# A change to a kernel

A Trainium2 kernel in raw Bass for eight cores. Each change is traced through the code before it is run; then its result is given, and at the end why.

## The reference

~~~python
import numpy as np
import jax
import jax.numpy as jnp
def _softmax(x, axis=-1):
    return jax.nn.softmax(x, axis=axis)
def _gelu(x):
    return jax.nn.gelu(x, approximate=True)
def _silu(x):
    return jax.nn.silu(x)
def _sigmoid(x):
    return jax.nn.sigmoid(x)
def _layernorm(x, axis=-1, eps=1e-5):
    m = jnp.mean(x, axis=axis, keepdims=True)
    v = jnp.var(x, axis=axis, keepdims=True)
    return (x - m) / jnp.sqrt(v + eps)
def _scatter_add(tgt, idx, src, axis=0):
    return tgt.at[idx].add(src)
def _segment_sum(src, seg, n):
    return jax.ops.segment_sum(src, seg, n)
kernel_name = 'mk_prb_d1_jaxref_1024_58c630'
def setup_inputs(seed: int = 0):
    np.random.seed(seed)
    _w = jnp.asarray
    def _L0_attn_setup():
        import math
        import jax, jax.numpy as jnp
        import numpy as np
        N_HEADS = 16
        D_EMBED = 1024
        key = jax.random.key(seed)
        ks = jax.random.split(key, 5)
        b, l, d = (2, 2048, D_EMBED)
        return {'x': jax.random.normal(ks[0], (b, l, d), dtype=jnp.float32), 'w_in': jax.random.normal(ks[1], (3 * d, d), dtype=jnp.float32) * 0.02, 'b_in': jax.random.normal(ks[2], (3 * d,), dtype=jnp.float32) * 0.02, 'w_out': jax.random.normal(ks[3], (d, d), dtype=jnp.float32) * 0.02, 'b_out': jax.random.normal(ks[4], (d,), dtype=jnp.float32) * 0.02}
    _L0_attn_in = _L0_attn_setup()
    def _L0_ffn_setup():
        import jax, jax.numpy as jnp
        import numpy as np
        TOP_K = 2
        key = jax.random.key(seed)
        ks = jax.random.split(key, 6)
        B, T, H, E, F = (2, 2048, 1024, 8, 4096)
        s = 0.02
        return {'hidden_states': jax.random.normal(ks[0], (B, T, H), dtype=jnp.float32), 'router_w': jax.random.normal(ks[1], (E, H), dtype=jnp.float32) * s, 'w1': jax.random.normal(ks[2], (E, F, H), dtype=jnp.float32) * s, 'b1': jax.random.normal(ks[3], (E, F), dtype=jnp.float32) * s, 'w2': jax.random.normal(ks[4], (E, H, F), dtype=jnp.float32) * s, 'b2': jax.random.normal(ks[5], (E, H), dtype=jnp.float32) * s}
    _L0_ffn_in = _L0_ffn_setup()
    _d = {
        "L0_attn_x": _L0_attn_in["x"],
        "L0_attn_w_in": _L0_attn_in["w_in"],
        "L0_attn_b_in": _L0_attn_in["b_in"],
        "L0_attn_w_out": _L0_attn_in["w_out"],
        "L0_attn_b_out": _L0_attn_in["b_out"],
        "L0_ffn_router_w": _L0_ffn_in["router_w"],
        "L0_ffn_w1": _L0_ffn_in["w1"],
        "L0_ffn_b1": _L0_ffn_in["b1"],
        "L0_ffn_w2": _L0_ffn_in["w2"],
        "L0_ffn_b2": _L0_ffn_in["b2"],
    }
    _x0 = _d["L0_attn_x"]
    _d["L0_attn_x"] = jax.random.normal(jax.random.fold_in(jax.random.key(seed), 1), (8, 2048, 1024), dtype=_x0.dtype)
    del _x0
    return _d
def reference(L0_attn_x, L0_attn_w_in, L0_attn_b_in, L0_attn_w_out, L0_attn_b_out, L0_ffn_router_w, L0_ffn_w1, L0_ffn_b1, L0_ffn_w2, L0_ffn_b2):
    def _L0_attn_ref(x, w_in, b_in, w_out, b_out):
        import math
        import jax, jax.numpy as jnp
        import numpy as np
        N_HEADS = 16
        D_EMBED = 1024
        b, l, d = x.shape
        h = N_HEADS
        scale = 1.0 / math.sqrt(d // h)
        x_proj = (x @ w_in.T + b_in).reshape(b, l, h, -1)
        q, k, v = jnp.split(x_proj, 3, axis=-1)
        att = jnp.einsum('blhd,bmhd->blmh', q, k) * scale
        att = jax.nn.softmax(att, axis=2)
        opt = jnp.einsum('blmh,blhd->blhd', att, v).reshape(b, l, d)
        return opt @ w_out.T + b_out
    def _L0_ffn_ref(hidden_states, router_w, w1, b1, w2, b2):
        import jax, jax.numpy as jnp
        import numpy as np
        TOP_K = 2
        x = hidden_states
        router_logits = jnp.einsum('bth,eh->bte', x, router_w)
        topk_values, topk_indices = jax.lax.top_k(router_logits, TOP_K)
        topk_weights = jax.nn.softmax(topk_values.astype(jnp.float32), axis=-1).astype(x.dtype)
        h1 = jnp.einsum('bth,efh->btef', x, w1) + b1
        h1 = jax.nn.gelu(h1, approximate=False)
        expert_outputs = jnp.einsum('btef,ehf->bteh', h1, w2) + b2
        gather_idx = topk_indices[..., None]
        topk_expert_outputs = jnp.take_along_axis(expert_outputs, gather_idx, axis=2)
        mixed_output = jnp.sum(topk_expert_outputs * topk_weights[..., None], axis=2)
        return mixed_output
    x = L0_attn_x
    xn = _layernorm(x, axis=-1)
    x = x + _L0_attn_ref(xn, L0_attn_w_in, L0_attn_b_in, L0_attn_w_out, L0_attn_b_out) + _L0_ffn_ref(xn, L0_ffn_router_w, L0_ffn_w1, L0_ffn_b1, L0_ffn_w2, L0_ffn_b2)
    return x
~~~

## The kernel

This version passes the check below. Parts that the changes do not touch are left out, as marked.

~~~python
import numpy as np
import concourse.bass as bass
import concourse.bacc as bacc
import concourse.mybir as mybir
from concourse.bass_utils import run_bass_kernel_spmd
F32 = mybir.dt.float32
BF16 = mybir.dt.bfloat16
I32 = mybir.dt.int32
AF = mybir.ActivationFunctionType
ALU = mybir.AluOpType
AX = mybir.AxisListType.X
ds = bass.ds
T = 2048
D = 1024
NH = 16
E = 8
F = 4096
ND = 8
NC = 32
NTT = 16
NS = 2 * T
NW = 16
CAP = 456
TAIL = CAP - 256
NXT = NW * 2 + NW * TAIL // 128
NT = 32
NB = 7
HB = NB * 128
HC = HB + NS + CAP
EPS = 1e-5
NOROW = 1 << 20
GROUPS = [list(range(6, 19)), list(range(19, 32)), list(range(0, 6)) + list(range(32, 39))]
PIECES = [(6, 13), (13, 19), (19, 26), (26, 32), (0, 6), (32, 39)]
STORE_ORDER = [4, 0, 1, 2, 3, 5]
def visit_rounds():
    def threes(head):
        starts = list(range(head, NC, 3))
        return ([list(range(head))] if head else []) + [list(range(i, min(i + 3, NC))) for i in starts]
    todo = [threes(1), threes(2), threes(0)]
    return [(g, todo[g][i]) for i in range(len(todo[0])) for g in ((0, 2, 1) if i == len(todo[2]) - 1 else (0, 1, 2))
            if i < len(todo[g])]
ROUNDS = visit_rounds()
def tile_order():
    order, ready, k = [], [], 0
    for g in range(NW):
        order += [2 * g, 2 * g + 1]
        while k < NXT - 2 * NW and k * 128 < (g + 1) * TAIL:
            order.append(2 * NW + k)
            k += 1
        ready.append(len(order))
    return order, ready
XORDER, XREADY = tile_order()
def placed_by(q):
    if q == 5:
        return NW
    return min(NW, E + (PIECES[q][1] * 128 - 1) // (CAP // 2 + 1))
def pieces_from(w):
    return [q for q, (a, b) in enumerate(PIECES[:5]) if w * CAP <= a * 128 < (w + 1) * CAP]
WPOS = [8196 + g * CAP * 4 for g in range(13)] + [2724 + g * CAP * 4 for g in range(3)]
HST1 = 0
HW0 = 31908
LN_ACT = (0, 2, 3, 5, 6, 8, 9, 11, 13)
def tiles_of_x(g):
    if g >= 13:
        return []
    a, b = WPOS[g] - 16384, WPOS[g] + CAP * 4 - 16384
    return [t for t in range(NTT) if a < (t + 1) * 1024 and t * 1024 < b]
def tile_parts(i):
    if i < 2 * NW:
        return [(i // 2, i % 2 * 128, 0, 128)]
    r0, parts = (i - 2 * NW) * 128, []
    for g in range(r0 // TAIL, (r0 + 127) // TAIL + 1):
        a, b = max(r0, g * TAIL), min(r0 + 128, (g + 1) * TAIL)
        parts.append((g, 256 + a - g * TAIL, a - r0, b - a))
    return parts
def gather_plan():
    plan, n = [], 0
    for tt in range(NTT):
        while n < NXT:
            g = max(w for w, _, _, _ in tile_parts(XORDER[n]))
            if g >= 13 or any(t > tt - 3 for t in tiles_of_x(g)) or n + 1 > 4 * (tt + 1):
                break
            n += 1
        plan.append(n)
    return plan
SORTED_BY = gather_plan()
LN_DVE = tuple(tt for tt in range(NTT) if tt not in LN_ACT)
WITHIN = "VectorE clamps every value of the table to this range"
def windows_at(n):
    first = SORTED_BY[-1]
    return [w for w in range(NW) if min(max(XREADY[w] + 1, first + w), NXT + 1) == n]
def cst_parts():
    e = np.arange(E, dtype=np.float32)
# ... lines 94 to 96 left out
    def rep(a):
        return np.broadcast_to(np.asarray(a, np.float32).reshape(1, -1), (128, np.size(a)))
    parts = [
        ("e8", rep(np.tile(8.0 - e, NTT))),
# ... lines 101 to 104 left out
        ("t32", rep(t * 128)),
        ("s32", t[None, :] * 128 + p[:, None]),
        ("p7", np.repeat(p[:, None], 7, axis=1)),
        ("b7", rep(np.arange(1, 8))),
        ("i128", rep(p)),
        ("tt32", rep(np.tile(np.arange(NTT), 2))),
        ("p1", p[:, None] + 1.0),
        ("tok", np.arange(NTT, dtype=np.float32)[None, :] * 128 + p[:, None]),
    ]
    return parts
CST = cst_parts()
NCST = sum(a.shape[1] for _, a in CST)
def build_nc():
    nc = bacc.Bacc("TRN2", target_bir_lowering=False)
    nc.disable_value_cache = True
    def dram_in(name, shape):
        return nc.dram_tensor(name, shape, F32, kind="ExternalInput").ap()
    d_x = dram_in("x", [T, D])
    d_wv = dram_in("wvr", [128, 8192])
    d_wo = dram_in("wor", [128, 8192])
    d_bvc = dram_in("bvc", [128, ND])
    d_b2b = dram_in("b2b", [E + 1, D])
    d_rout = dram_in("rout", [128, ND * E])
    d_w1 = dram_in("w1r", [NC, 128, 8192])
    d_b1c = dram_in("b1c", [128, E * NC])
    d_w2 = dram_in("w2r", [NC, 128, 8192])
    d_tri = dram_in("tri", [128, 384])
    d_cst = dram_in("cst", [128, NCST])
    d_out = nc.dram_tensor("out", [T, D], F32, kind="ExternalOutput").ap()
    d_xn = nc.dram_tensor("xn", [T, D], BF16, kind="Internal").ap()
    d_base = nc.dram_tensor("base", [T, D], F32, kind="Internal").ap()
    d_z = nc.dram_tensor("z", [T, D], F32, kind="Internal").ap()
    d_of = nc.dram_tensor("of", [NS, 4], I32, kind="Internal").ap()
    d_h = [nc.dram_tensor(f"h{q}", [128, NC, (b - a) * 128], BF16, kind="Internal").ap()
           for q, (a, b) in enumerate(PIECES)]
    A = nc.alloc_sbuf_tensor
    big = A("big", [128, 32768], F32).ap()
    ring = A("ring", [128, 32768], BF16).ap()
    hr = A("hr", [128, HC], BF16).ap()
    tri = A("tris", [128, 384], BF16).ap()
    b1w = A("b1w", [128, NC * NW], F32).ap()
    mask = A("mask", [128, 39], F32).ap()
    pay = A("pay", [128, 32 * 4], I32).ap()
    row_of = A("row_of", [128, NT * 4], I32).ap()
    zero = A("zero", [128, 1], F32).ap()
    slots = A("slots", [128, 4 * NTT], I32).ap()
    rows = A("rows", [128, NXT], I32).ap()
    tabs = A("tabs", [128, 4 * NW + NT + 3 * NB], I32).ap()
    tb_pe, tb_n = tabs[:, 0:NW], tabs[:, NW:2 * NW]
    tb_h, tb_b1 = tabs[:, 2 * NW:3 * NW], tabs[:, 3 * NW:4 * NW]
    tb_e2 = tabs[:, 4 * NW:4 * NW + NT]
    tb_hb = tabs[:, 4 * NW + NT:4 * NW + NT + NB]
    tb_yb = tabs[:, 4 * NW + NT + NB:4 * NW + NT + 2 * NB]
    tb_wb = tabs[:, 4 * NW + NT + 2 * NB:]
    xnT = big[:, 0:8192].bitcast(BF16)
    xnr = big[:, 8192:16384].bitcast(BF16)
    def x_tile(tt):
        return big[:, 16384 + tt * 1024:16384 + (tt + 1) * 1024]
    XW = ND * CAP
    xw = [big[:, a:a + XW // 2].bitcast(BF16) for a in WPOS]
    def xw_part(g, at, n):
        return xw[g].rearrange("p (c t) -> p c t", c=ND)[:, :, at:at + n]
    hst = [hr, big[:, HST1:HST1 + HC // 2].bitcast(BF16)]
    hw = [big[:, HW0 + i * CAP // 2:HW0 + (i + 1) * CAP // 2].bitcast(BF16) for i in range(3)]
    wvm = ring[:, 16384:24576]
    wo = ring[:, 24576:32768]
    stage = [ring[:, 24576 + i * 1024:24576 + (i + 1) * 1024] for i in range(8)]
    tmp = ring[:, 8192:16384].bitcast(F32)
    used = [0]
    def temp(n):
        used[0] += n
        return tmp[:, used[0] - n:used[0]]
    cst_all = temp(NCST)
    cst, at = {}, 0
    for name, a in CST:
        cst[name] = cst_all[:, at:at + a.shape[1]]
        at += a.shape[1]
    b1c = hr[:, 3584:3584 + 2 * E * NC].bitcast(F32)
# ... lines 183 to 207 left out
    lof, hif, rwf = temp(32), temp(32), temp(NXT)
    assert used[0] <= 4096, used[0]
    iden, ltri, ones = tri[:, 0:128], tri[:, 128:256], tri[:, 256:384]
    rout = hr[:, 384:448]
# ... lines 212 to 217 left out
    PSB = [nc.alloc_psum_tensor(f"P{i}", [128, 1024], F32).ap() for i in range(4)]
    bank = [PSB[i // 2][:, (i % 2) * 512:(i % 2 + 1) * 512] for i in range(8)]
    tb16 = [bank[i].bitcast(BF16) for i in range(4)]
    LGP, TRP, RWP = bank[2], bank[3], bank[2]
# ... lines 222 to 265 left out
    v_y = sem("v_y")
    v_out = sem("v_out")
    a_zero = sem("a_zero")
    a_sd = sem("a_sd")
    a_xn = sem("a_xn")
# ... lines 271 to 281 left out
            bank_of[n] = b
            bank_free[n] = last.get(b)
            last[b] = n + 1
    visits = []
    for r, (g, ks) in enumerate(ROUNDS):
        for i, v in enumerate(GROUPS[g]):
            visits.append((v, ks, 2 * r + (0 if i < PIECES[2 * g][1] - PIECES[2 * g][0] else 1)))
    last_visit = {}
    seen, first_visit, final_visit = set(), set(), {}
    for m, (v, ks, n) in enumerate(visits):
        for k in ks:
            last_visit[k] = m + 1
        if v not in seen:
            first_visit.add(m)
        seen.add(v)
        final_visit[v] = m + 1
    piece_end = {}
    for m, (v, ks, n) in enumerate(visits):
        piece_end[n] = m + 1
    NV = len(visits)
    TILES_FREE = [[i for i in range(9, 31) if (min((i + 1) * 1024, HW0) - 8196 - 1) // (CAP * 4) == w]
                  for w in range(NW)]
    TILES_LATE = [6, 7, 8, 31]
    FIRST = [i for w in range(NW) for i in TILES_FREE[w]] + TILES_LATE + list(range(6))
    assert sorted(FIRST) == list(range(NT))
    FINAL = sorted(range(NT), key=lambda i: max(final_visit[i], final_visit[38]))
    def h_stored(c, q):
        return dma_h[c % 2][q], 16 * (c // 2 + 1)
    with nc.Block() as blk:
        @blk.tensor
        def _(t):
            def logits(tt):
                if tt in LN_ACT:
                    t.wait_ge(a_xT, LN_ACT.index(tt) + 1)
                else:
                    t.wait_ge(v_xT, LN_DVE.index(tt) + 1)
                for d in range(ND):
                    mm = t.matmul(LGP[:, tt * 8:tt * 8 + 8], xnT[:, d * T + tt * 128:d * T + tt * 128 + 128],
                                  rout[:, d * E:(d + 1) * E], start=(d == 0), stop=(d == ND - 1))
                mm.then_inc(pe_log, 1)
            t.wait_ge(dma_const, 16 * 4)
            for tt in range(NTT):
                t.wait_ge(a_xn, tt + 1)
                for d in range(ND):
                    mm = t.transpose(tbx[tt % 4][:, d * 128:(d + 1) * 128],
                                     xnr[:, tt * D + d * 128:tt * D + (d + 1) * 128], iden)
                mm.then_inc(pe_tr, 1)
                if tt >= 3:
                    logits(tt - 3)
            for tt in range(NTT - 3, NTT):
# ... lines 332 to 335 left out
            def row_numbers():
                t.wait_ge(v_lo, 1)
                for j in range(32):
                    mm = t.matmul(RWP[:, 0:2 * NXT], oh_lo[:, j * 128:(j + 1) * 128],
                                  tok_hi[:, j * 2 * NXT:(j + 1) * 2 * NXT], start=(j == 0), stop=(j == 31))
                mm.then_inc(pe_rows, 1)
            t.wait_ge(dma_wo, 64)
            for ic in range(ND + 1):
                pr = PSB[2 + ic % 2]
                if ic < ND and ic % 2 == 0:
                    t.wait_ge(dma_wv[ic // 2], 16)
                if ic == 6:
# ... lines 348 to 367 left out
            def sorted_x(n, i):
                t.wait_ge(dma_rb[n % 8], 16 * (n // 8 + 1))
                if n == 0:
                    t.wait_ge(v_wT, 2)
                if n >= 4 and n % 2 == 0:
                    t.wait_ge(v_xw, n // 2 - 1)
                if n >= 4 and n % 2 == 1:
                    t.wait_ge(a_xw, n // 2 - 1)
                for d in range(ND):
                    mm = t.transpose(tb16[n % 4][:, d * 128:(d + 1) * 128],
                                     stage[n % 8][:, d * 128:(d + 1) * 128], iden)
                mm.then_inc(pe_xt, 1)
            er, sr = [], []
            PE = [mybir.EngineType.PE]
            def load_registers():
                t.wait_ge(v_tab, 1)
                _, regs = nc.values_load_multi_w_load_instructions(
                    tb_pe[0:1, :], engines=PE, min_val=0, max_val=7 * 1024, skip_runtime_bounds_check_because=WITHIN)
                er.extend(regs)
                _, nn = nc.values_load_multi_w_load_instructions(
                    tb_n[0:1, :], engines=PE, min_val=1, max_val=CAP, skip_runtime_bounds_check_because=WITHIN)
                for w in range(NW):
                    s_w = t.shape_register(w)
                    t.move_shape([s_w], [[(1, nn[w])]])
                    sr.append(s_w)
            sorted_tiles = 0
            for tt in range(NTT):
# ... lines 395 to 401 left out
                for d in range(ND):
                    for j in range(2):
                        t.matmul(pr[:, j * 512:(j + 1) * 512],
                                 xnT[:, d * T + tt * 128:d * T + tt * 128 + 128],
                                 wvm[:, d * 1024 + j * 512:d * 1024 + j * 512 + 512],
                                 start=(d == 0), stop=False)
                if tt == 0:
                    t.wait_ge(v_wT, 2)
                    t.wait_ge(a_mg, 9)
                for j in range(2):
                    mm = t.matmul(pr[:, j * 512:(j + 1) * 512], wTe[0:10, tt * 128:(tt + 1) * 128],
                                  b2e[0:10, j * 512:(j + 1) * 512], start=False, stop=True)
                mm.then_inc(pe_at, 1)
                if tt == 6:
# ... lines 416 to 420 left out
            def weights(c, w):
                if w == 0:
                    r = t.alloc_register(f"chunk{c}")
                    t.reg_mov(r, (c % 4) * 8192)
                    chunk_base[c] = t.snap(r, min_val=0, max_val=3 * 8192)
                aps = [ring[:, ds(er[w] + chunk_base[c] + d * 128, 128)] for d in range(ND)]
                for a in aps:
                    t.lower_ap(a, for_matmul_weights=True)
                return aps
            def window(c, w, wt):
                n = c * NW + w
                if w == 0:
                    t.wait_ge(dma_ring[c % 4], 64 * (c // 4 + 1))
                if c == 0:
                    t.wait_ge(v_xw, (XREADY[w] + 1) // 2)
                    t.wait_ge(a_xw, XREADY[w] // 2)
                if bank_free[n] is not None:
                    t.wait_ge(a_h, bank_free[n])
                elif c == 0:
# ... lines 440 to 445 left out
                mm.then_inc(pe_h, 1)
            nc.disable_value_cache = False
            wt = weights(0, 0)
            for n in range(sorted_tiles, NXT + 2):
# ... lines 450 to 455 left out
            for n in range(NW, NC * NW):
                ahead = weights((n + 1) // NW, (n + 1) % NW) if n + 1 < NC * NW else None
                window(n // NW, n % NW, wt)
                wt = ahead
# ... lines 460 to 462 left out
            t.wait_ge(a_h, NC * NW)
            for m, (v, ks, n) in enumerate(visits):
                if m == 0 or visits[m - 1][2] != n:
                    t.wait_ge(dma_hp[n % 2], 16 * (n // 2 + 1))
# ... lines 467 to 471 left out
                pr = PSB[m % 4]
                q = [i for i, (a, b) in enumerate(PIECES) if a <= v < b][0]
                nt = PIECES[q][1] - PIECES[q][0]
                for ki, k in enumerate(ks):
                    h0 = ki * nt * 128 + (v - first) * 128
                    for j in range(2):
                        w0 = (k % 4) * 8192 + j * 512
                        if v < NT:
                            rhs = ring[:, ds(e2[v] + w0, 512)]
                        else:
                            rhs = ring[:, w0 + (v - NT + 1) * 1024:w0 + (v - NT + 1) * 1024 + 512]
                        mm = t.matmul(pr[:, j * 512:(j + 1) * 512], hp[n % 2][:, h0:h0 + 128], rhs,
                                      start=(ki == 0), stop=(ki == len(ks) - 1))
                mm.then_inc(pe_y, 1)
        @blk.scalar
        def _(s):
            def evict_xT(tt):
                s.wait_ge(pe_tr, tt + 1)
                s.activation(xnT.rearrange("p (c t) -> p c t", c=ND)[:, :, tt * 128:(tt + 1) * 128],
                             tbx[tt % 4].rearrange("p (c t) -> p c t", c=ND), AF.Identity).then_inc(a_xT, 1)
            def deviation(g):
                s.wait_ge(v_mv, g + 1)
                s.activation(sd[:, 2 * g:2 * g + 2], mv.rearrange("p (t k) -> p t k", k=2)[:, 2 * g:2 * g + 2, 1],
                             AF.Sqrt, bias=epsc).then_inc(a_sd, 1)
            s.wait_ge(v_step, 1)
            deviation(0)
            for tt in range(NTT + 2):
                if tt < NTT:
                    if tt % 2 == 0 and tt < NTT - 2:
                        deviation(tt // 2 + 1)
                    s.wait_ge(v_nb, tt // 2 + 1)
# ... lines 503 to 524 left out
            def evict_xw(n, i):
                s.wait_ge(pe_xt, n + 1)
                parts = tile_parts(i)
                for g, _, _, _ in parts:
                    if g >= 13 and "xT" not in freed:
                        s.wait_ge(pe_at, NTT)
                        freed.append("xT")
# ... lines 532 to 539 left out
            def gelu(c, w):
                n = c * NW + w
                s.wait_ge(pe_h, n + 1)
                if n == 0:
                    s.wait_ge(dma_base[NTT - 1], 16)
                if n >= 3:
                    s.wait_ge(v_hc, n - 2)
                s.activation(hw[n % 3], bank[bank_of[n]][:, 0:CAP], AF.Gelu,
                             bias=b1w[:, c * NW + w:c * NW + w + 1]).then_inc(a_h, 1)
            for i in range(2):
                s.wait_ge(dma_xn[i], 16 * ND)
            for n in range(NXT + 2):
                if n < NXT and n % 2 == 1:
                    evict_xw(n, XORDER[n])
                for w in windows_at(n):
                    gelu(0, w)
            def clear(i):
                s.activation(big[:, i * 1024:(i + 1) * 1024], zero.to_broadcast([128, 1024]),
                             AF.Identity).then_inc(a_zero, 1)
            for n in range(NW, NC * NW):
                gelu(n // NW, n % NW)
                if n >= (NC - 1) * NW:
                    for i in TILES_FREE[n % NW]:
                        clear(i)
            s.wait_ge(v_hc, NC * NW)
            for i in TILES_LATE:
                clear(i)
            for q in range(6):
# ... lines 568 to 571 left out
        def _(v):
            steps = [0]
            def step(ins):
                steps[0] += 1
                ins.then_inc(v_step, 1)
                v.wait_ge(v_step, steps[0])
            def c3(ap, k):
                return ap.rearrange("p (t k) -> p t k", k=k)
            def bc(ap, n, k):
                return ap.unsqueeze(2).to_broadcast([128, n, k])
            def bcm(ap, n, k):
                return ap.unsqueeze(1).to_broadcast([128, n, k])
            v.memset(cum[0], 0.0)
            v.memset(cum[1], 0.0)
# ... lines 586 to 590 left out
            def stats(g):
                for tt in (2 * g, 2 * g + 1):
                    xt = x_tile(tt)
                    v.wait_ge(dma_x[tt], 16)
                    v.bn_stats(bnst[:, tt * 12:tt * 12 + 6], xt[:, 0:512])
                    step(v.bn_stats(bnst[:, tt * 12 + 6:tt * 12 + 12], xt[:, 512:1024]))
                    ins = v.bn_aggr(mv[:, 2 * tt:2 * tt + 2], bnst[:, tt * 12:tt * 12 + 12])
                ins.then_inc(v_mv, 1)
            def scales(g):
                v.wait_ge(a_sd, g + 1)
                step(v.reciprocal(rstd[:, 2 * g:2 * g + 2], sd[:, 2 * g:2 * g + 2]))
                v.scalar_tensor_tensor(nb[:, 2 * g:2 * g + 2], c3(mv, 2)[:, 2 * g:2 * g + 2, 0], -1.0,
                                       rstd[:, 2 * g:2 * g + 2], ALU.mult, ALU.mult).then_inc(v_nb, 1)
            def evict_xT(tt):
                v.wait_ge(pe_tr, tt + 1)
                v.tensor_copy(xnT.rearrange("p (c t) -> p c t", c=ND)[:, :, tt * 128:(tt + 1) * 128],
                              tbx[tt % 4].rearrange("p (c t) -> p c t", c=ND)).then_inc(v_xT, 1)
# ... lines 608 to 616 left out
            v.wait_ge(pe_log, NTT)
            e8 = cst["e8"]
            step(v.tensor_copy(lg, LGP[:, 0:128]))
            step(v.reduce_max(m1, c3(lg, 8), axis=AX))
# ... lines 621 to 633 left out
            step(v.tensor_copy(cum[0][:, 64:192], TRP[:, 128:256]))
            for i, k in enumerate((1, 2, 4, 8)):
                a, b = cum[i % 2], cum[(i + 1) % 2]
                step(v.tensor_add(b[:, 64:192], a[:, 64:192], a[:, 64 - 8 * k:192 - 8 * k]))
            incl = cum[0]
            cnt = incl[:, 184:192]
            v.tensor_add(rk, TRP[:, 0:128], incl[:, 56:184])
            step(v.tensor_tensor(c3(kc, 9), bc(cnt, 8, 9), bcm(cst["k9"], 8, 9), ALU.is_gt))
            step(v.reduce_sum(kf, c3(kc, 9), axis=AX))
            step(v.tensor_scalar_max(kr, kf, 1.0))
# ... lines 644 to 648 left out
            step(v.tensor_copy(ofc[0][:, 25:32], kf[:, 0:7]))
            for i, k in enumerate((1, 2, 4)):
                a, b = c3(ofc[i % 2], 16), c3(ofc[(i + 1) % 2], 16)
                step(v.tensor_add(b[:, :, 8:16], a[:, :, 8:16], a[:, :, 8 - k:16 - k]))
# ... lines 653 to 664 left out
            rs, cs, gs, vs = (sf8[:, i * 32:(i + 1) * 32] for i in range(4))
            v.tensor_copy(slots[:, 32:64], cs)
            step(v.tensor_tensor(c3(cw, 8), bcm(cst["m8"], 32, 8), bc(vs, 32, 8), ALU.mult))
            step(v.tensor_tensor(c3(cw, 8), c3(cw, 8), bc(rs, 32, 8), ALU.is_le))
            step(v.reduce_sum(ci, c3(cw, 8), axis=AX))
            v.tensor_add(gs, gs, ci)
            step(v.tensor_mul(vs, vs, ci))
            step(v.tensor_sub(pf, rs, vs))
            v.tensor_scalar(cs, gs, float(TAIL - 256), float(NW * 256 - 256), ALU.mult, ALU.add)
            step(v.scalar_tensor_tensor(rs, gs, 256.0, pf, ALU.mult, ALU.add))
            step(v.scalar_tensor_tensor(cs, pf, 256.0, cs, ALU.is_ge, ALU.mult))
            ps = slots[:, 0:32]
            step(v.tensor_add(ps, rs, cs))
            v.tensor_scalar(hi7, ps, 7, 0, ALU.arith_shift_right, ALU.arith_shift_right)
            step(v.tensor_scalar(lo7, ps, 127, 0, ALU.bitwise_and, ALU.bitwise_or))
            v.tensor_copy(hif, hi7)
            step(v.tensor_copy(lof, lo7))
            i128 = cst["i128"]
            step(v.tensor_tensor(c3(oh_hi, NXT), bcm(i128[:, 0:NXT], 32, NXT), bc(hif, 32, NXT), ALU.is_equal))
            v.wait_ge(dma_xn[0], 16 * ND)
            v.tensor_tensor(c3(oh_lo, 128), bcm(i128, 32, 128), bc(lof, 32, 128), ALU.is_equal)
            v.tensor_scalar_mul(c3(tok_hi, 2 * NXT)[:, :, 0:NXT], c3(oh_hi, NXT), cst["p1"])
            v.tensor_tensor(c3(tok_hi, 2 * NXT)[:, :, NXT:2 * NXT], c3(oh_hi, NXT), bc(cst["tt32"], 32, NXT),
                            ALU.mult).then_inc(v_lo, 1)
            pf4 = pay.bitcast(F32)
            ids = c3(pay, 4)
            wt1, wt2 = c3(pf4, 4)[:, 0:NTT, 2], c3(pf4, 4)[:, NTT:2 * NTT, 2]
            v.memset(ids[:, :, 0:2], NOROW)
            step(v.memset(ids[:, :, 2:4], 0))
            v.tensor_copy(ids[:, 0:NTT, 0], cst["tok"])
            v.tensor_copy(ids[:, NTT:2 * NTT, 1], cst["tok"])
            v.tensor_scalar(hi7, slots[:, 32:64], 7, 0, ALU.arith_shift_right, ALU.arith_shift_right)
            step(v.tensor_scalar(lo7, slots[:, 32:64], 127, 0, ALU.bitwise_and, ALU.bitwise_or))
            v.scalar_tensor_tensor(slots[:, 32:64], lo7, float(NT), hi7, ALU.mult, ALU.add)
            v.wait_ge(a_exp, 1)
            step(v.tensor_scalar_add(den, ex, 1.0))
            step(v.reciprocal(wt1, den))
            step(v.tensor_mul(wt2, ex, wt1))
            v.tensor_tensor(c3(wmf, 8), c3(oh1, 8), bc(wt1, NTT, 8), ALU.mult)
            step(v.tensor_tensor(c3(eq, 8), c3(oh2, 8), bc(wt2, NTT, 8), ALU.mult))
            v.tensor_add(c3(wm, 10)[:, :, 1:9], c3(wmf, 8), c3(eq, 8)).then_inc(v_wm, 1)
            v.wait_ge(pe_rows, 1)
            step(v.tensor_scalar(rwf, RWP[:, NXT:2 * NXT], 128.0, -1.0, ALU.mult, ALU.add))
            step(v.tensor_add(rwf, rwf, RWP[:, 0:NXT]))
            step(v.tensor_scalar(cw[:, 0:NXT], rwf, 0.0, float(NOROW), ALU.is_lt, ALU.mult))
            v.tensor_add(rows, rwf, cw[:, 0:NXT]).then_inc(v_rows, 1)
            v.wait_ge(v_rows, 1)
            step(v.tensor_tensor(c3(cw[:, 0:NW * 7], 7), bcm(wb[:, 1:8], NW, 7), bc(cst["wn"], NW, 7), ALU.is_le))
            step(v.reduce_sum(ew, c3(cw[:, 0:NW * 7], 7), axis=AX))
            v.tensor_add(endc, cnt, off)
            step(v.tensor_mul(ac, wb, we8))
            step(v.tensor_sub(ac, off, ac))
            step(v.tensor_tensor(c3(ohw, 8), bcm(cst["e0"], NW, 8), bc(ew, NW, 8), ALU.is_equal))
            step(v.tensor_tensor(c3(sel, 8), c3(ohw, 8), bcm(ac, NW, 8), ALU.mult))
            step(v.reduce_sum(sf, c3(sel, 8), axis=AX))
# ... lines 720 to 722 left out
            step(v.reduce_sum(wf, c3(sel, 8), axis=AX))
            step(v.tensor_mul(cw[:, 0:NW], cst["wn"], wf))
            step(v.tensor_add(sf, sf, cw[:, 0:NW]))
            step(v.tensor_sub(nf, nf, sf))
            step(v.tensor_tensor(nf, nf, wf, ALU.min))
            v.tensor_scalar(tb_n, nf, 1.0, float(CAP), ALU.max, ALU.min)
            v.tensor_scalar(tb_h, sf, float(NS), float(HB), ALU.min, ALU.add)
            v.tensor_scalar_mul(tb_pe, ew, 1024.0)
            v.tensor_scalar_mul(tb_b1, ew, float(NC))
            step(v.tensor_tensor(c3(cw[:, 0:NT * 7], 7), bcm(off[:, 1:8], NT, 7), bc(cst["t32"], NT, 7), ALU.is_le))
            step(v.reduce_sum(et, c3(cw[:, 0:NT * 7], 7), axis=AX))
            v.tensor_scalar_mul(tb_e2, et, 1024.0)
            step(v.tensor_tensor(c3(cw[:, 0:NT * 7], 7), bcm(off[:, 1:8], NT, 7), bc(cst["s32"], NT, 7), ALU.is_le))
            step(v.reduce_sum(es, c3(cw[:, 0:NT * 7], 7), axis=AX))
            v.tensor_tensor(mask[:, 0:NT], es, et, ALU.is_equal)
# ... lines 738 to 744 left out
            step(v.scalar_tensor_tensor(gt, tbf, 128.0, off[:, 1:8], ALU.mult, ALU.is_lt))
            step(v.scalar_tensor_tensor(es[:, 0:7], tbf, 128.0, cst["p7"], ALU.mult, ALU.add))
            step(v.tensor_tensor(c3(cw[:, 0:49], 7), bcm(off[:, 1:8], 7, 7), bc(es[:, 0:7], 7, 7), ALU.is_le))
            step(v.reduce_sum(et[:, 0:7], c3(cw[:, 0:49], 7), axis=AX))
            step(v.tensor_tensor(et[:, 0:7], et[:, 0:7], cst["b7"], ALU.is_equal))
            v.tensor_mul(mask[:, NT:39], et[:, 0:7], gt).then_inc(v_tab, 1)
            v.wait_ge(pe_wt, 1)
# ... lines 752 to 754 left out
            DVE = [mybir.EngineType.DVE]
            _, hb = nc.values_load_multi_w_load_instructions(
                tb_hb[0:1, :], engines=DVE, min_val=HB, max_val=HB + NS - 128, skip_runtime_bounds_check_because=WITHIN)
            _, hc = nc.values_load_multi_w_load_instructions(
                tb_h[0:1, :], engines=DVE, min_val=HB, max_val=HB + NS, skip_runtime_bounds_check_because=WITHIN)
            freed = []
            def evict_xw(n, i):
# ... lines 762 to 783 left out
            def place_h(c, w):
                n = c * NW + w
                if c >= 2:
                    for q in pieces_from(w):
                        v.wait_ge(*h_stored(c - 2, q))
                v.wait_ge(a_h, n + 1)
                if n >= 1:
                    v.wait_ge(v_hc, n)
                v.tensor_copy(hst[c % 2][:, ds(hc[w], CAP)], hw[n % 3]).then_inc(v_hc, 1)
            def copy_bounds(c):
                v.wait_ge(v_hc, (c + 1) * NW)
                if c >= 2:
                    v.wait_ge(*h_stored(c - 2, 5))
                for b in range(NB):
                    v.tensor_copy(hst[c % 2][:, b * 128:(b + 1) * 128],
                                  hst[c % 2][:, ds(hb[b], 128)]).then_inc(v_bc, 1)
            for n in range(SORTED_BY[-1], NXT + 4):
                if n < NXT and n % 2 == 0:
                    evict_xw(n, XORDER[n])
                for w in windows_at(n - 2):
                    place_h(0, w)
            copy_bounds(0)
            def weigh_masks():
                _, wb = nc.values_load_multi_w_load_instructions(
                    tb_wb[0:1, :], engines=DVE, min_val=2, max_val=(NT - 1) * 4 + 2,
                    skip_runtime_bounds_check_because=WITHIN)
                wrow = row_of.bitcast(F32)
                v.wait_ge(dma_of, 16)
                v.tensor_mul(mask[:, 0:NT], mask[:, 0:NT], c3(wrow, 4)[:, :, 2])
                for b in range(NB):
                    v.tensor_mul(mask[:, NT + b:NT + b + 1], mask[:, NT + b:NT + b + 1], wrow[:, ds(wb[b], 1)])
# ... lines 815 to 823 left out
            prev = {}
            for m, (vi, ks, n) in enumerate(visits):
                v.wait_ge(pe_y, m + 1)
                if m in first_visit and vi == GROUPS[2][0]:
                    for q in range(6):
                        v.wait_ge(*h_stored(NC - 1, q))
                mk = mask[:, vi:vi + 1]
                if vi >= NT:
                    yt = big[:, ds(yb[vi - NT], 1024)]
                    v.wait_ge(v_y, m)
                    v.scalar_tensor_tensor(yt, PSB[m % 4], mk, yt, ALU.mult, ALU.add).then_inc(v_y, 1)
                    bound = m + 1
                    continue
                yt = big[:, vi * 1024:(vi + 1) * 1024]
                if m in first_visit:
                    v.wait_ge(dma_y0[vi], 16)
                else:
                    v.wait_ge(v_y, max(prev[vi], bound))
                v.scalar_tensor_tensor(yt, PSB[m % 4], mk, yt, ALU.mult, ALU.add).then_inc(v_y, 1)
                prev[vi] = m + 1
            for j, i in enumerate(FINAL):
                v.wait_ge(dma_zg[j % NTT], 16 * (j // NTT + 1))
                yt = big[:, i * 1024:(i + 1) * 1024]
                v.tensor_add(yt, yt, ring[:, j % NTT * 2048:(j % NTT + 1) * 2048].bitcast(F32)).then_inc(v_out, 1)
        @blk.gpsimd
        def _(g):
            g.dma_start(tri, d_tri).then_inc(dma_const, 16)
            g.dma_start(rout, d_rout).then_inc(dma_const, 16)
            g.dma_start(bvc, d_bvc).then_inc(dma_const, 16)
            g.dma_start(b2e[1:10, :], d_b2b).then_inc(dma_const, 16)
            g.dma_start(cst_all, d_cst).then_inc(dma_cst, 16)
            g.dma_start(b1c, d_b1c).then_inc(dma_cst, 16)
            def row4(ap):
                return ap.rearrange("p (a n) -> p a n", a=4)
            def load_chunk(r, quarters=range(4)):
                src = d_w1[r] if r < NC else d_w2[r - NC]
                for i in quarters:
                    if r >= 4 and r < 36:
                        g.wait_ge(pe_h, min((r - 3) * NW + 4 * i, NC * NW))
                        if r >= NC and i == 1:
                            for q in range(6):
                                g.wait_ge(*h_stored(r - 4, q))
                    elif r >= 36:
                        g.wait_ge(pe_y, min(last_visit[r - 36] + 2 * i, NV))
                    g.dma_start(ring[:, (r % 4) * 8192 + i * 2048:(r % 4) * 8192 + (i + 1) * 2048],
                                src[:, i * 2048:(i + 1) * 2048]).then_inc(dma_ring[r % 4], 16)
            g.wait_ge(dma_x[10], 16)
            for i in range(4):
                g.dma_start(wo[:, i * 2048:(i + 1) * 2048], d_wo[:, i * 2048:(i + 1) * 2048]).then_inc(dma_wo, 16)
            for i in range(4):
                g.dma_start(wvm[:, i * 2048:(i + 1) * 2048],
                            d_wv[:, i * 2048:(i + 1) * 2048]).then_inc(dma_wv[i], 16)
            load_chunk(0)
            def gather_xn(n):
                if n >= 8:
                    g.wait_ge(pe_xt, n - 7)
                i = XORDER[n]
                g.indirect_dma_start(stage[n % 8], None, d_xn,
                                     bass.IndirectOffsetOnAxis(ap=rows[:, i:i + 1], axis=0),
                                     bounds_check=T - 1, oob_is_err=False).then_inc(dma_rb[n % 8], 16)
            g.wait_ge(v_rows, 1)
            for i in range(2):
                g.wait_ge(dma_xn[i], 16 * ND)
# ... lines 887 to 890 left out
            g.wait_ge(pe_wt, 1)
            for n in range(16, SORTED_BY[-1] + 8):
                if n % 4 == 0 and n < 32:
                    load_chunk(1, [n // 4 - 4])
                gather_xn(n)
            g.wait_ge(pe_at, NTT)
            load_chunk(2)
            for n in range(SORTED_BY[-1] + 8, NXT):
                gather_xn(n)
            g.wait_ge(pe_xt, NXT)
            load_chunk(3)
            g.wait_ge(v_wm, 1)
            for r in range(4, 8):
                load_chunk(r)
                for j in range(8 * (r - 4), 8 * (r - 3)):
                    g.indirect_dma_start(
                        d_of, bass.IndirectOffsetOnAxis(ap=slots[:, 32 + j:33 + j], axis=0),
                        pay[:, 4 * j:4 * j + 4], None).then_inc(dma_sc, 16)
            for r in range(8, NC + 3):
                load_chunk(r)
            def row_index(i, k):
                return bass.IndirectOffsetOnAxis(ap=row_of[:, 4 * i + k:4 * i + k + 1], axis=0)
            g.wait_ge(dma_of, 16)
            for j, i in enumerate(FIRST):
                if i == 0:
                    load_chunk(NC + 3)
                g.wait_ge(a_zero, j + 1)
                g.indirect_dma_start(big[:, i * 1024:(i + 1) * 1024], None, d_base, row_index(i, 0),
                                     bounds_check=T - 1, oob_is_err=False).then_inc(dma_y0[i], 16)
            for r in range(NC + 4, 2 * NC):
                load_chunk(r)
            for i in FINAL:
                g.wait_ge(v_y, max(final_visit[i], final_visit[38]))
                g.indirect_dma_start(d_z, row_index(i, 1), big[:, i * 1024:(i + 1) * 1024], None,
                                     bounds_check=T - 1, oob_is_err=False).then_inc(dma_z, 16)
            def gather_z(j):
                g.indirect_dma_start(ring[:, j % NTT * 2048:(j % NTT + 1) * 2048].bitcast(F32), None, d_z,
                                     row_index(FINAL[j], 0), bounds_check=T - 1,
                                     oob_is_err=False).then_inc(dma_zg[j % NTT], 16)
            g.wait_ge(dma_z, 16 * NT)
            for j in range(NTT):
                gather_z(j)
            for j, i in enumerate(FINAL):
                g.wait_ge(v_out, j + 1)
                g.indirect_dma_start(d_out, row_index(i, 0), big[:, i * 1024:(i + 1) * 1024], None,
                                     bounds_check=T - 1, oob_is_err=False).then_inc(dma_out, 16)
                if j + NTT < NT:
                    gather_z(j + NTT)
            g.wait_ge(dma_out, 16 * NT)
        @blk.sync
        def _(sy):
            for tt in range(NTT):
                sy.dma_start(x_tile(tt), d_x[tt * 128:(tt + 1) * 128, :]).then_inc(dma_x[tt], 16)
            for tt in range(NTT):
                sy.wait_ge(a_xn, tt + 1)
                sy.dma_start(d_xn[tt * 128:(tt + 1) * 128, :], xnr[:, tt * D:(tt + 1) * D]).then_inc(dma_xn[tt // ND], 16)
            for tt in range(NTT):
                sy.wait_ge(v_base, tt + 1)
                sy.dma_start(d_base[tt * 128:(tt + 1) * 128, :], x_tile(tt)).then_inc(dma_base[tt], 16)
            def load_h(n):
                r, i = n // 2, n % 2
                g, ks = ROUNDS[r]
                q = 2 * g + i
                if n >= 2:
                    sy.wait_ge(pe_y, piece_end[n - 2])
                else:
                    for k in range(6):
                        sy.wait_ge(*h_stored(NC - 2, k))
                for c in (ks[-1], ks[-1] - 1):
                    if c >= 0:
                        sy.wait_ge(*h_stored(c, q))
                nt = PIECES[q][1] - PIECES[q][0]
                sy.dma_start(hp[n % 2][:, 0:len(ks) * nt * 128].rearrange("p (k n) -> p k n", k=len(ks)),
                             d_h[q][:, ks[0]:ks[-1] + 1, :]).then_inc(dma_hp[n % 2], 16)
            for c in range(NC):
                if c == 12:
                    sy.wait_ge(dma_sc, 16 * 32)
                    sy.dma_start(row_of.rearrange("p (t k) -> p t k", k=4),
                                 d_of.rearrange("(p t) k -> p t k", p=128)).then_inc(dma_of, 16)
                if c == NC - 1:
                    load_h(0)
                    load_h(1)
                for q in STORE_ORDER:
                    a, b = PIECES[q]
                    sy.wait_ge(v_hc, c * NW + placed_by(q))
                    if q == 5:
                        sy.wait_ge(v_bc, (c + 1) * NB)
                        h0 = 0
                    else:
                        h0 = HB + a * 128
                    sy.dma_start(d_h[q][:, c, :],
                                 hst[c % 2][:, h0:h0 + (b - a) * 128]).then_inc(dma_h[c % 2][q], 16)
            for n in range(2, 2 * len(ROUNDS)):
                load_h(n)
    return nc
_CACHE = {}
def _prep(inputs):
    w_in = np.asarray(inputs["L0_attn_w_in"], np.float32)
    b_in = np.asarray(inputs["L0_attn_b_in"], np.float32)
    w_out = np.asarray(inputs["L0_attn_w_out"], np.float32)
    b_out = np.asarray(inputs["L0_attn_b_out"], np.float32)
    rw = np.asarray(inputs["L0_ffn_router_w"], np.float32)
    w1 = np.asarray(inputs["L0_ffn_w1"], np.float32)
    b1 = np.asarray(inputs["L0_ffn_b1"], np.float32)
    w2 = np.asarray(inputs["L0_ffn_w2"], np.float32)
    b2 = np.asarray(inputs["L0_ffn_b2"], np.float32)
    wv = w_in.reshape(NH, 192, D)[:, 128:192, :].reshape(D, D)
    bv = b_in.reshape(NH, 192)[:, 128:192].reshape(D)
    asc = np.ascontiguousarray
    wvr = asc(wv.reshape(ND, 128, ND, 128).transpose(1, 2, 0, 3)).reshape(128, 8192)
    wor = asc(w_out.T.reshape(ND, 128, D).transpose(1, 0, 2)).reshape(128, 8192)
    bvc = asc(bv.reshape(ND, 128).T)
    b2b = asc(np.concatenate([b2, b_out[None, :]], axis=0))
    rout = asc(rw.T.reshape(ND, 128, E).transpose(1, 0, 2)).reshape(128, ND * E)
    w1r = asc(w1.reshape(E, NC, 128, ND, 128).transpose(1, 4, 0, 3, 2)).reshape(NC, 128, 8192)
    b1c = asc(b1.reshape(E, NC, 128).transpose(2, 0, 1)).reshape(128, E * NC)
    w2r = asc(w2.reshape(E, D, NC, 128).transpose(2, 3, 0, 1)).reshape(NC, 128, 8192)
    k = np.arange(128)
    tri = np.concatenate([np.eye(128), k[:, None] < k[None, :], np.ones((128, 128))], axis=1)
    cst = asc(np.concatenate([a for _, a in CST], axis=1).astype(np.float32))
    return dict(wvr=wvr, wor=wor, bvc=bvc, b2b=b2b, rout=rout, w1r=w1r, b1c=b1c, w2r=w2r,
                tri=asc(tri.astype(np.float32)), cst=cst)
def kernel(**inputs):
    x = np.ascontiguousarray(np.asarray(inputs["L0_attn_x"], np.float32))
    w = _prep(inputs)
    if "nc" not in _CACHE:
        _CACHE["nc"] = build_nc()
    nc = _CACHE["nc"]
    in_maps = [dict(x=np.ascontiguousarray(x[c]), **w) for c in range(8)]
    res = run_bass_kernel_spmd(nc, in_maps, core_ids=list(range(8)))
    return np.stack([np.asarray(res.results[c]["out"]) for c in range(8)], axis=0)
~~~

## The check

Each version is built for the chip and then run in the instruction-level simulator with its race detector on. The run must end, and the outputs must be finite and agree with the reference within bounds. A version can fail by a data race, a semaphore race, a deadlock, NaN or inf, wrong values, a read of memory that it has not written, or a refusal by the build. The simulator fills memory that was never written with NaN and refuses most reads of bytes that still belong to an earlier tile. The race detector takes semaphore waits and drains, with what follows from them, as order. Queue order serves between TensorE's matmuls and transposes, except in the row-tile case below; on another engine it does not order a compute instruction's write after an earlier compute instruction's read, whatever the distance. It also counts as data races, when nothing orders them, two engines on one PSUM bank and 32-partition quadrant, reads included; two matmuls from different row tiles of one tiling mode into one bank and quadrant; and two Pool instructions in which different Q7 cores both read or both write the same 16 partitions, the cores being counted from each operand's start partition. A wait on an engine's compute instruction covers its earlier compute instructions. Most reads of SBUF or PSUM bytes last written under another tensor's name are refused, padding included.

## Change 1, to the kernel above

~~~diff
--- before.py
+++ after.py
@@ -37,6 +37,7 @@
         starts = list(range(head, NC, 3))
         return ([list(range(head))] if head else []) + [list(range(i, min(i + 3, NC))) for i in starts]
     todo = [threes(1), threes(2), threes(0)]
+    todo[0][-2:] = [[NC - 4, NC - 3], [NC - 2, NC - 1]]
     return [(g, todo[g][i]) for i in range(len(todo[0])) for g in ((0, 2, 1) if i == len(todo[2]) - 1 else (0, 1, 2))
             if i < len(todo[g])]
 ROUNDS = visit_rounds()
@@ -133,7 +134,7 @@
     d_out = nc.dram_tensor("out", [T, D], F32, kind="ExternalOutput").ap()
     d_xn = nc.dram_tensor("xn", [T, D], BF16, kind="Internal").ap()
     d_base = nc.dram_tensor("base", [T, D], F32, kind="Internal").ap()
-    d_z = nc.dram_tensor("z", [T, D], F32, kind="Internal").ap()
+    d_z = nc.dram_tensor("z", [NS, D], F32, kind="Internal").ap()
     d_of = nc.dram_tensor("of", [NS, 4], I32, kind="Internal").ap()
     d_h = [nc.dram_tensor(f"h{q}", [128, NC, (b - a) * 128], BF16, kind="Internal").ap()
            for q, (a, b) in enumerate(PIECES)]
@@ -302,9 +303,12 @@
     TILES_FREE = [[i for i in range(9, 31) if (min((i + 1) * 1024, HW0) - 8196 - 1) // (CAP * 4) == w]
                   for w in range(NW)]
     TILES_LATE = [6, 7, 8, 31]
-    FIRST = [i for w in range(NW) for i in TILES_FREE[w]] + TILES_LATE + list(range(6))
-    assert sorted(FIRST) == list(range(NT))
+    CLEARED = [i for w in range(NW) for i in TILES_FREE[w]] + TILES_LATE + list(range(6))
+    FIRST = list(range(9, 19)) + [6, 7, 8] + list(range(19, NT)) + list(range(6))
+    assert sorted(FIRST) == sorted(CLEARED) == list(range(NT))
     FINAL = sorted(range(NT), key=lambda i: max(final_visit[i], final_visit[38]))
+    def z_place(j):
+        return ring[:, j % NTT * 2048:(j % NTT + 1) * 2048].bitcast(F32)
     def h_stored(c, q):
         return dma_h[c % 2][q], 16 * (c // 2 + 1)
     with nc.Block() as blk:
@@ -689,10 +693,11 @@
             pf4 = pay.bitcast(F32)
             ids = c3(pay, 4)
             wt1, wt2 = c3(pf4, 4)[:, 0:NTT, 2], c3(pf4, 4)[:, NTT:2 * NTT, 2]
-            v.memset(ids[:, :, 0:2], NOROW)
-            step(v.memset(ids[:, :, 2:4], 0))
+            step(v.memset(pay, NOROW))
             v.tensor_copy(ids[:, 0:NTT, 0], cst["tok"])
-            v.tensor_copy(ids[:, NTT:2 * NTT, 1], cst["tok"])
+            v.tensor_copy(ids[:, 0:NTT, 1], slots[:, 32 + NTT:64])
+            v.tensor_copy(ids[:, NTT:2 * NTT, 1], slots[:, 32:32 + NTT])
+            v.tensor_copy(ids[:, 0:NTT, 3], slots[:, 32:32 + NTT])
             v.tensor_scalar(hi7, slots[:, 32:64], 7, 0, ALU.arith_shift_right, ALU.arith_shift_right)
             step(v.tensor_scalar(lo7, slots[:, 32:64], 127, 0, ALU.bitwise_and, ALU.bitwise_or))
             v.scalar_tensor_tensor(slots[:, 32:64], lo7, float(NT), hi7, ALU.mult, ALU.add)
@@ -844,7 +849,7 @@
             for j, i in enumerate(FINAL):
                 v.wait_ge(dma_zg[j % NTT], 16 * (j // NTT + 1))
                 yt = big[:, i * 1024:(i + 1) * 1024]
-                v.tensor_add(yt, yt, ring[:, j % NTT * 2048:(j % NTT + 1) * 2048].bitcast(F32)).then_inc(v_out, 1)
+                v.tensor_add(yt, yt, z_place(j)).then_inc(v_out, 1)
         @blk.gpsimd
         def _(g):
             g.dma_start(tri, d_tri).then_inc(dma_const, 16)
@@ -860,7 +865,7 @@
                 for i in quarters:
                     if r >= 4 and r < 36:
                         g.wait_ge(pe_h, min((r - 3) * NW + 4 * i, NC * NW))
-                        if r >= NC and i == 1:
+                        if i == 1:
                             for q in range(6):
                                 g.wait_ge(*h_stored(r - 4, q))
                     elif r >= 36:
@@ -911,30 +916,31 @@
             def row_index(i, k):
                 return bass.IndirectOffsetOnAxis(ap=row_of[:, 4 * i + k:4 * i + k + 1], axis=0)
             g.wait_ge(dma_of, 16)
-            for j, i in enumerate(FIRST):
+            for i in FIRST:
+                if i == 19:
+                    load_chunk(NC + 3, [0])
                 if i == 0:
-                    load_chunk(NC + 3)
-                g.wait_ge(a_zero, j + 1)
+                    load_chunk(NC + 3, [1, 2, 3])
+                g.wait_ge(a_zero, CLEARED.index(i) + 1)
                 g.indirect_dma_start(big[:, i * 1024:(i + 1) * 1024], None, d_base, row_index(i, 0),
                                      bounds_check=T - 1, oob_is_err=False).then_inc(dma_y0[i], 16)
             for r in range(NC + 4, 2 * NC):
                 load_chunk(r)
             for i in FINAL:
                 g.wait_ge(v_y, max(final_visit[i], final_visit[38]))
-                g.indirect_dma_start(d_z, row_index(i, 1), big[:, i * 1024:(i + 1) * 1024], None,
-                                     bounds_check=T - 1, oob_is_err=False).then_inc(dma_z, 16)
+                g.indirect_dma_start(d_z, row_index(i, 1), big[:, i * 1024:(i + 1) * 1024],
+                                     None).then_inc(dma_z, 16)
             def gather_z(j):
-                g.indirect_dma_start(ring[:, j % NTT * 2048:(j % NTT + 1) * 2048].bitcast(F32), None, d_z,
-                                     row_index(FINAL[j], 0), bounds_check=T - 1,
+                g.indirect_dma_start(z_place(j), None, d_z, row_index(FINAL[j], 3), bounds_check=NS - 1,
                                      oob_is_err=False).then_inc(dma_zg[j % NTT], 16)
             g.wait_ge(dma_z, 16 * NT)
-            for j in range(NTT):
+            for j in range(1, NTT, 2):
                 gather_z(j)
             for j, i in enumerate(FINAL):
                 g.wait_ge(v_out, j + 1)
                 g.indirect_dma_start(d_out, row_index(i, 0), big[:, i * 1024:(i + 1) * 1024], None,
                                      bounds_check=T - 1, oob_is_err=False).then_inc(dma_out, 16)
-                if j + NTT < NT:
+                if j % 2 == 1 and j + NTT < NT:
                     gather_z(j + NTT)
             g.wait_ge(dma_out, 16 * NT)
         @blk.sync
@@ -982,6 +988,11 @@
                                  hst[c % 2][:, h0:h0 + (b - a) * 128]).then_inc(dma_h[c % 2][q], 16)
             for n in range(2, 2 * len(ROUNDS)):
                 load_h(n)
+            sy.wait_ge(dma_z, 16 * NT)
+            for j in range(0, NT, 2):
+                if j >= NTT:
+                    sy.wait_ge(v_out, j - NTT + 1)
+                sy.dma_start(z_place(j), d_z[FINAL[j] * 128:(FINAL[j] + 1) * 128, :]).then_inc(dma_zg[j % NTT], 16)
     return nc
 _CACHE = {}
 def _prep(inputs):
~~~

### Trace

1. Hunks, in order.
   - `todo[0][-2:]` becomes `[28,29]`, `[30,31]` (group 0 rounds).
   - `d_z` grows from T to NS rows.
   - `CLEARED` and `FIRST` are split; `z_place(j)` names the ring places.
   - `pay` is filled differently: column 1 takes the partner's position, column 3 the own position.
   - The VectorE add uses `z_place`.
   - The `h_stored(r - 4, q)` wait at `i == 1` now applies to r = 4..35.
   - The first gathers follow the new `FIRST`, and chunk 35 is loaded as [0], then [1,2,3].
   - The `d_z` scatter has no bound. The Pool gather uses column 3, odd j only.
   - The sync queue loads even j directly, on `dma_zg[j % NTT]`.

2. Rounds. `threes(1)` is [0], [1,2,3], ..., [28,29,30], [31], which is 12 entries. The last two become [28,29], [30,31], so the length stays 12 and chunks 0..31 each occur once. `todo[1]` and `todo[2]` have 11 entries. At i=10 the order is (0,[28,29]), (2,[30,31]), (1,[29,30,31]), then (0,[30,31]). The final round needs ring places 2 and 3, and nothing replaces chunks 28..31, since r ends at 63 and `last_visit[r - 36]` ends at chunk 27.

3. Can a chunk load wait on a visit that needs that chunk? r=63 waits for `last_visit[27] + 2*i`. Chunk 27 is last used at i=9 by group 2, [27,28,29]. The next 13 visits use only [28,29], so +6 is reached without chunk 31. r=62 waits for `last_visit[26]`, the end of group 1 at i=9, plus 6, inside the 13 visits of [27,28,29]. r=61 waits for `last_visit[25]`, the end of group 0 at i=9, plus 6, inside [26,27,28]. No cycle. An h piece is at most 3*7*128 columns, as before. `load_h` waits for `h_stored` of `ks[-1]` and `ks[-1] - 1`, which covers two-chunk rounds. The PE wait lines between `load_h`'s data and the matmul are left out.

4. Payload. Which value do the copies from `slots[:, 32:64]` take? It holds `cs`, the sorted position, from `v.tensor_copy(slots[:, 32:64], cs)`, and many `step` waits follow it. The in-place rewrite to `lo7*32 + hi7` comes later. Between lie the three new copies, `hi7`, and `step(...lo7...)`. The wait on that step covers the earlier copies, so the write after their reads is ordered. `step(v.memset(pay, NOROW))` finishes before the copies that overwrite parts of it. The step count is unchanged: one removed, one added. Positions below 4096 are exact in fp32.

5. Are all columns defined? Column 0: token for the first choice, NOROW for the second. Column 1: the partner's position for both halves. Column 2: `wt1` and `wt2` fill all 32 entries. Column 3: own position for the first choice, NOROW for the second. The final `v_wm` increment follows all of these, and Pool waits for it before scattering. `d_of` receives 32*128 = 4096 distinct rows, so `row_of` is full.

6. `d_z` layout. Position s goes to `d_of` row (s mod 128)*32 + s//128, and `row_of` reads `(p t)`, so tile t, partition p is s = 128t + p. The second choice's y is scattered to z[position of the first], and the first's y to z[position of the second]. This is a permutation of 4096 rows: every row is written once and the missing bound is never exceeded. The even load `d_z[FINAL[j] * 128:...]` gives partition p row 128i + p, which is the partner. The odd gather with column 3 gives the same row for first choices. The sum, base plus both weighted outputs, leaves through column 0.

7. Do skipped rows of an odd gather read unwritten bytes? NOROW exceeds NS - 1, so those ring rows keep w2 weights, initialised and finite as fp32 words for weights near 0.02. Those sums fall in second-choice rows, whose column 0 is NOROW, so they never leave. Even loads fill all rows.

8. Ring overwrite by the sync queue. `sy.wait_ge(dma_z, 16 * NT)` counts all 32 scatters. Pool issued them after `v_y >= max(final_visit[i], final_visit[38])`. The maximum over tiles is NV, because boundary visits 32..37 precede 38 within their rounds. VectorE waited for `pe_y` at each visit, so the ring's weight reads and loads are finished. All of `d_z` has landed before any read of it.

9. `dma_zg` on two queues. j and j+16 have the same parity, so each semaphore has one issuer. Sync at j=16 waits for `v_out >= 1`, at 18 for 3, at 30 for 15. The VectorE add of j-16 had already waited for value 16 and read the place, so neither the semaphore nor the data races. Pool at j=1 waits for `v_out >= 2` before gathering 17; at j=15 it waits for 16 before 31. Progress: adds 0..15 need only the first batch, add 16 needs `v_out` 1, add 17 needs `v_out` 2. No cycle. `yt` is written only after its scatter read was counted in `dma_z`.

10. Clearing order. ScalarE clears `TILES_FREE`: (10240-8197)//1824 = 1 for tile 9, rising to 12 for tile 30. Then come 6, 7, 8, 31 and 0..5. The index waits are 1 for tile 9, 10 for 18, 23 for 6, 25 for 8, 11 for 19, 26 for 31 and 27 for 0. Each covers its own clear. The lines clearing 0..5 are partly left out, but both versions number them 27..32. Tile 6 needs `v_hc` = 512, which needs only first-phase chunks, already loaded or queued by Pool.

11. Chunk 35. Quarter 0 waits for `pe_h` 512, so ring place 3 has been read. Quarters 1..3 wait for `h_stored(31, q)`. Sync reaches that store after `load_h(0)` and `load_h(1)`, whose waits are on chunk 30 and chunk 0 stores. Neither needs a gather. Chunk 35 (k=3) is first needed in group 0's second round, after groups 1 and 2; VectorE's waits for tiles 19..31 and 0..5 need no visit that uses it. No cycle.

12. The wider `i == 1` wait. r=4 waits for all six stores of chunk 0, including q=5 through `v_bc`. Chunks 0..3 are loaded by then, so `copy_bounds(0)` is reached even if chunk 1 windows come first. r=7 waits for chunk 3 stores, then issues the last scatters. Sync needs `dma_sc` only at c=12, so r=16, waiting for chunk 12, comes after all scatters. Could a later store's increments meet this wait? The store of c+2 follows placements that waited for `h_stored(c, q)`, or `copy_bounds` for q=5, so the value identifies chunk c.

13. Boundary visits write dynamic tiles. By their first round in group 2, VectorE has waited for `dma_y0` of 6..31 and then 0..5, so the altered gather order exposes nothing. Operands: int32 copies in SBUF on VectorE, and a plain fp32 DRAM-to-SBUF DMA on sync, both legal.

14. Weighing. No fault follows from the printed lines. The riskiest new access is the sync load into `z_place(j)`, which reads `d_z` and overwrites the weights. It is closed by `sy.wait_ge(dma_z, 16 * NT)` and, for reuse, `sy.wait_ge(v_out, j - NTT + 1)`. The forecast is a pass, with residual doubt on the left-out PE wait lines.

Verdict before the run: it passes the check (chance of passing: 87 in 100).

### Result

The version passed the check. It also gave the right result on a Trainium2 chip.

## Why change 1 passed

A near version produced NaN or inf:

~~~text
NonfiniteError: z has 57344 nan elements, 43.75%
~~~

From that version to this one:

~~~diff
--- before.py
+++ after.py
@@ -696,4 +696,5 @@
             step(v.memset(pay, NOROW))
             v.tensor_copy(ids[:, 0:NTT, 0], cst["tok"])
+            v.tensor_copy(ids[:, 0:NTT, 1], slots[:, 32 + NTT:64])
             v.tensor_copy(ids[:, NTT:2 * NTT, 1], slots[:, 32:32 + NTT])
             v.tensor_copy(ids[:, 0:NTT, 3], slots[:, 32:32 + NTT])
@@ -928,6 +929,6 @@
             for i in FINAL:
                 g.wait_ge(v_y, max(final_visit[i], final_visit[38]))
-                g.indirect_dma_start(d_z, row_index(i, 1), big[:, i * 1024:(i + 1) * 1024], None,
-                                     bounds_check=NS - 1, oob_is_err=False).then_inc(dma_z, 16)
+                g.indirect_dma_start(d_z, row_index(i, 1), big[:, i * 1024:(i + 1) * 1024],
+                                     None).then_inc(dma_z, 16)
             def gather_z(j):
                 g.indirect_dma_start(z_place(j), None, d_z, row_index(FINAL[j], 3), bounds_check=NS - 1,
~~~

The riskiest spot is the plain sync load `sy.dma_start(z_place(j), d_z[FINAL[j] * 128:(FINAL[j] + 1) * 128, :])`. It reads all 128 rows of a tile whichever choice each row holds, so every row of the sixteen tiles with even `j` must have been written, second-choice positions included. Column 1 of the payload decides that. `v.tensor_copy(ids[:, NTT:2 * NTT, 1], slots[:, 32:32 + NTT])` sends each second choice's output to its first choice's position, and `v.tensor_copy(ids[:, 0:NTT, 1], slots[:, 32 + NTT:64])` sends the first choice's output the other way. Together they form a permutation, and `sy.wait_ge(dma_z, 16 * NT)` makes every scatter land before a load.

The near version lacked the second copy. First-choice rows kept `NOROW` from `step(v.memset(pay, NOROW))`, and `bounds_check=NS - 1, oob_is_err=False` skipped them. The rows at second-choice positions were then never written. The message fits: 57344 is 56 rows of 1024, and 43.75% of 131072, one 128-row load. Likely 56 rows of the reported tile held second choices. The odd gathers name only first-choice positions, which were written. The original kernel also read only written rows. The deciding rule, a read only of written rows, comes from the check, and the addresses come from the code.

The trace in hindsight. The forecast was right. Step 6 decided it: column 1 is a permutation, "every row is written once", which the near version's NaN confirms from the other side.

Step 7 is false in "those ring rows keep w2 weights". That holds for the first eight odd gathers; in the other eight, j = 17 to 31, a skipped row holds what gather j-16 left there.

Step 8 is false in "because boundary visits 32..37 precede 38". The maximum is NV because the last round is group 0, and tile 18 makes its last visit.

Steps 3 and 10 touched left-out PE wait and ScalarE clearing lines. The pass settles those doubts for the simulator, and the chip's right result is separate evidence for the hardware.

To carry over. When an indexed gather that skips rows becomes a plain load of whole tiles, check that the earlier scatters write every row of the source, including rows whose values are never used in the output.
